# A change to a kernel

A Trainium2 kernel in raw Bass. Each change is traced through the code before it is run; then its result is given, and at the end why.

## The inputs

The reference program's inputs, by name, type and shape:

~~~text
L0_attn_x: float32 [1, 1024, 256]
L0_attn_W_q: float32 [256, 256]
L0_attn_W_kv: float32 [256, 256]
L0_attn_W_o: float32 [256, 256]
L0_ffn_ln1_w: float32 [256]
L0_ffn_ln2_w: float32 [256]
L0_ffn_Wq: float32 [256, 256]
L0_ffn_Wk: float32 [256, 256]
L0_ffn_Wv: float32 [256, 256]
L0_ffn_Wo: float32 [256, 256]
L0_ffn_A: float32 [256, 16]
L0_ffn_B: float32 [16, 1024]
L0_ffn_W_in_base: float32 [1024, 256]
L0_ffn_W_up_base: float32 [1024, 256]
L0_ffn_W_down: float32 [256, 1024]
~~~

## The kernel

This version passes the check below. Parts that the changes do not touch are left out, as marked.

~~~python
from contextlib import ExitStack
import concourse.bass as bass
import numpy as np
from concourse import mybir
P = 128
S = 1024
D = 256
H = 16
HD = D // H
F = 1024
R = 16
NT = S // P
NI = D // P
NF = F // P
BANK = 512
NC = S // BANK
HPH = P // HD
G = 4
NG = H // G
VW = 32
SLOTS = 6
KROWS = SLOTS * HD
MROWS = 3
# ... lines 24 to 37 left out
C_DFT, C_IDFT, C_IDENT, C_TRI, C_ONES, C_LATER, C_BLOCK, C_MASK, C_END = (
    0, 128, 256, 384, 512, 640, 768, 776, 776 + S)
def constants():
    n, k = np.arange(HD)[:, None], np.arange(1, HD // 2)[None, :]
    angle = 2 * np.pi * n * k / HD
    dft = np.zeros((HD, HD))
    dft[:, 0] = 1 / np.sqrt(HD)
    dft[:, 1:HD // 2] = np.cos(angle) * np.sqrt(2 / HD)
    dft[:, HD // 2] = (-1.0) ** n[:, 0] / np.sqrt(HD)
    dft[:, HD // 2 + 1:] = -np.sin(angle) * np.sqrt(2 / HD)
# ... lines 48 to 53 left out
    c[:, C_DFT:C_DFT + P] = np.kron(np.eye(HPH), dft)
# ... lines 55 to 60 left out
    c[:, C_MASK + S - P:C_MASK + S] = np.where(np.triu(np.ones((P, P)), 1) > 0, LOWEST, 0)
    return c
def attention_steps():
    return [(c, b, max(0, b * P - c * BANK)) for c in range(NC) for b in range((c + 1) * BANK // P)]
# ... lines 65 to 70 left out
CHUNKS = [score_chunks(c) for c in range(NC)]
NU = NG * NC
QT = BANK // P
RING = 3
PRING = 6
TURN_AFTER = 3
def ring_uses():
    uses = []
    for u in range(NU):
        for n in range(len(CHUNKS[u % NC])):
# ... lines 81 to 87 left out
def attention_order():
# ... lines 89 to 93 left out
    use = m = step = tile = 0
    never = float("inf")
    while step < NG * NSTEP:
# ... lines 97 to 102 left out
        elif m < 2 * NG * NSTEP:
            g, n = divmod(m // 2, NSTEP)
            if m < PRING or (m - PRING) // 2 in weighed:
                at_pair = max(landed.get(g * NC + STEPS[n][0], never), exp_done.get(m - 2, 0))
        if 2 * step + 1 in exp_done:
            at_weigh = max(exp_done[2 * step + 1], pv_free if STEPS[step % NSTEP][1] == 0 else 0)
        _, _, kind = min((max(pe, at), rank, kind) for rank, (at, kind) in enumerate(
            ((at_use, RING_USE), (at_pair, PAIR), (at_weigh, WEIGH), (at_values, VALUES))))
        if kind == RING_USE:
# ... lines 112 to 116 left out
            else:
                u, n = USES[use]
                keys = CHUNKS[u % NC][n][3]
                pe = max(pe, at_use) + keys * 0.42
                dve = max(dve, pe + handoff) + 70 + keys * 1.04
                if n == len(CHUNKS[u % NC]) - 1:
# ... lines 123 to 150 left out
PROJECTIONS = [(hf, c, w) for hf in range(NI) for c in range(NC) for w in range(2)]
FIRST_TURN = NG * NSTEP - 7
# ... lines 153 to 155 left out
class Counted:
    def __init__(self, sem):
        self.sem, self.value = sem, 0
    def mark(self, ins, by=1):
        ins.then_inc(self.sem, by)
        self.value += by
        return self.value
def seq_preln_kernel(nc, x, wq, wkv, wo_t, ln, fwq_t, fwk_t, fwv, fwo, a, b, win_t, wup_t,
                     wdown_t, consts, out):
    with ExitStack() as ctx:
        def sb(name, shape, dt=F32):
            return ctx.enter_context(nc.sbuf_tensor(name, shape, dt))
        def sem(name):
            return ctx.enter_context(nc.semaphore(name))
        def next_base():
            return -(-nc.sbuf_base // ALIGNED) * ALIGNED
        class Region:
            def __init__(self, name, columns):
                self.base = next_base()
                self.all, self.at = sb(name, [P, columns]), 0
# ... lines 176 to 188 left out
        def placed(name, shape, base, offset=0):
            return nc.alloc_sbuf_tensor_at(name, shape, F32R, offset=base + offset)
        spread = nc.dram_tensor("spread", (2, 3, NG, HD, G * S), BF16, kind="Internal").ap()
# ... lines 192 to 196 left out
        cst = sb("cst", [P, C_END])
        dft, idft = cst[:, C_DFT:C_DFT + P], cst[:, C_IDFT:C_IDFT + P]
        ident, tri = cst[:, C_IDENT:C_IDENT + P], cst[:, C_TRI:C_TRI + P]
        ones = cst[:, C_ONES:C_ONES + P]
        x_sb = region_b.take(NT, D)
        w_q = region_a.take(NI, D)
        w_kv = region_a.take(NI, D)
        w_o = region_a.take(NI, D)
# ... lines 205 to 207 left out
        f_o = region_a.take(NI, D)
        a_sb = sb("a_sb", [P, NI, R])
        lnw = sb("lnw", [P, 2, NI])
        spec_w = region_a.take(NI, 2 * D)
        spec_o = region_a.take(NI, D)
        m_sb = sb("m_sb", [P, NI, R])
        m_block = sb("m_block", [P, NI, HPH, R])
        w_u = sb("w_u", [P, NI, D + R])
        stats = sb("stats", [P, NT, 6])
        mv = sb("mv", [P, NT, 2])
# ... lines 218 to 223 stand in the diff
        ss = sb("ss", [P, 2, 2 * H])
        norm = sb("norm", [P, 2, 2 * H])
        inv_norm = sb("inv_norm", [P, 2, 2 * H])
        qkn = region_a.take(2, 2 * D)
        kv_sum = region_b.take(NT, D)
        prod = region_d.take(2, D)
        cross = region_d.take(2, 2, H, HD // 2)
        prod_t = region_d.take(2, D)
        x1 = region_d.take(2, D)
        stats2 = sb("stats2", [P, 2, 6])
        mv2 = sb("mv2", [P, 2, 2])
        vars2 = sb("vars2", [P, 2, 2])
        stds2 = sb("stds2", [P, 2, 2])
        scales = sb("scales", [P, 2, 2])
        u = region_d.take(2, D)
        h0 = region_d.take(2, D)
        base = sb("base", [P, NT, D])
        ut_base, u_t = next_base(), sb("u_t", [P, NI, S])
        part = [[region_c.take(3, S, dt=BF16) for hf in range(NI)] for w in range(2)]
        rest = sb("rest", [P, 2, BANK])
        q_base, q_stack = next_base(), sb("q_stack", [P, H, S], BF16)
        k_base, k_stack = next_base(), sb("k_stack", [P, H, S], BF16)
        vals_base, vals = next_base(), sb("vals", [P, NT, H, VW])
        ha = sb("ha", [P, NT, R])
        probs = region_a.again().take(PRING, 2, BANK)
        ident_b, later_b = sb("ident_b", [P, P], BF16), sb("later_b", [P, P], BF16)
        junk = sb("junk", [P, RING, BANK], BF16)
        mpart = sb("mpart", [P, 2, NC, QT, G])
        mrest = sb("mrest", [P, QT, G])
        mparts = sb("mparts", [P, 2, QT, MROWS, G], BF16)
        mrows = sb("mrows", [MROWS * G, 2, BANK], BF16)
        o_t = region_b.again().take(NG, S)
        linv = sb("linv", [P, 2, H])
        onorm = sb("onorm", [P, 2, H, R])
        attn_a = sb("attn_a", [P, NT, R])
        tanh_a = sb("tanh_a", [P, NT, R])
        mod_h = sb("mod_h", [P, NT, R])
        region_e.again()
        mod_rest = onorm[:, 0, 0:NT, :]
        mod_parts = region_e.take(NT, SLOTS, R, dt=BF16)
        mod_t = region_e.take(S, dt=BF16)[0:KROWS, :]
        region_d.again()
        b_sb, b_rest = region_d.take(F)[0:R, :], region_d.take(F)[0:R, :]
        b_parts = region_d.take(3, F, dt=BF16)[0:R, :, :]
        b_stack = region_d.take(F, dt=BF16)[0:KROWS, :]
        region_c.again()
        w_in, w_up, w_down = region_c.take(NI, F), region_c.take(NI, F), region_c.take(NF, D)
        W = 4 * NI * F
        w_in_lo = placed("w_in_lo", [P, NI, F], region_c.base)
        w_up_lo = placed("w_up_lo", [P, NI, F], region_c.base, W)
        w_down_lo = placed("w_down_lo", [P, NF, D], region_c.base, 2 * W)
# ... lines 275 to 277 left out
        w_up_hi = placed("w_up_hi", [P, NI, F], k_base)
        u_hi = placed("u_hi", [P, NI, S], q_base, group_bytes)
        w_down_hi = placed("w_down_hi", [P, NF, D], k_base, group_bytes)
        H_BYTES = 4 * 2 * S
        places = [(region_a.base, 0), (region_a.base, H_BYTES), (region_a.base, 2 * H_BYTES),
                  (q_base, 2 * group_bytes), (q_base, 3 * group_bytes),
                  (k_base, 2 * group_bytes), (k_base, 3 * group_bytes), (vals_base, 0)]
        hidden = [placed(f"hidden{f}", [P, 2, S], *places[f]) for f in range(NF)]
        gate = vals[:, NT // 2:, :, :].rearrange("p t h v -> p (t h v)").rearrange("p (n m) -> p n m", m=BANK)
        y_sb = region_b.again().take(NT, D)
        bank = [ctx.enter_context(nc.psum_tensor(f"bank{n}", [P, BANK], F32)) for n in range(4, 7)]
        pair = [ctx.enter_context(nc.psum_tensor(f"pair{n}", [P, 2, BANK], F32)) for n in range(2)]
# ... lines 290 to 297 stand in the diff
        stored = sem("stored")
        pe_spec, pe_speco, pe_m, pe_wu = sem("pe_spec"), sem("pe_speco"), sem("pe_m"), sem("pe_wu")
        pe_xt, pe_qk, pe_cum, pe_pt, pe_y, pe_ut = (sem(f"pe_{n}") for n in ("xt", "qk", "cum", "pt", "y", "ut"))
        pe_proj, pe_vals = sem("pe_proj"), sem("pe_vals")
        pe_ring, pe_pair, pe_pv = sem("pe_ring"), sem("pe_pair"), sem("pe_pv")
        pe_ot, pe_modt, pe_gate, pe_up, pe_down = (sem(f"pe_{n}") for n in ("ot", "modt", "gate", "up", "down"))
        spec_ready, speco_ready, m_ready, mblock_ready, wu_ready = (
            sem(n) for n in ("spec_ready", "speco_ready", "m_ready", "mblock_ready", "wu_ready"))
        xn_ready, xt_ready, sq_ready, kvn_ready, qn_ready, sum_ready = (
# ... lines 307 to 312 stand in the diff
        var_ready, std_ready, ss_ready, norm_ready, var2_ready, std2_ready = (
            sem(n) for n in ("var_ready", "std_ready", "ss_ready", "norm_ready", "var2_ready", "std2_ready"))
        ring_read, exp_ready, masks_ready, maxp_ready, ot_ready = (
            sem(n) for n in ("ring_read", "exp_ready", "masks_ready", "maxp_ready", "ot_ready"))
        lsum_read, attn_ready, tanh_ready, mod_ready, modt_ready = (
            sem(n) for n in ("lsum_read", "attn_ready", "tanh_ready", "mod_ready", "modt_ready"))
        bparts_ready, wsplit_ready, mparts_ready = sem("bparts_ready"), sem("wsplit_ready"), sem("mparts_ready")
        silu_ready, gated, high_ready, hid_ready, y_ready = (
            sem(n) for n in ("silu_ready", "gated", "high_ready", "hid_ready", "y_ready"))
# ... lines 322 to 340 stand in the diff
                        src = spread[w, part0:part0 + (slots if w else 1), g]
                        sp.dma_start(stack[slot * HD:(slot + slots) * HD, g * G:(g + 1) * G, :],
                                     src.broadcast_to([slots, HD, G * S])).then_inc(stacked[g], 16)
            for n, (hf, c, w) in enumerate(PROJECTIONS):
                sp.wait_ge(part1, n + 1)
                sp.wait_ge(part2, n + 1)
                sp.wait_ge(part3, n + 1)
                sp.dma_start(
# ... lines 349 to 351 left out
                if n == 2 * NC - 1:
                    sp.wait_ge(parts_out[0], 16 * 2 * NC)
                    load_stacks(0)
                    load_stacks(1)
            for un in range(NU):
                g, c = divmod(un, NC)
                sp.wait_ge(ring_read, UNIT_READY[un])
                sp.dma_start(q_stack[KROWS:KROWS + MROWS, g * G:(g + 1) * G, c * BANK:(c + 1) * BANK],
                             mrows[:, un % 2, :]).then_inc(max_landed[un], 16)
                if un < 2:
                    sp.wait_ge(parts_out[1], 16 * 2 * NC)
                    load_stacks(NG // NI + un)
                if un == 1:
                    sp.wait_ge(base_ready, NT)
                    sp.wait_ge(pe_ut, NT)
                    sp.dma_start(b_sb, b).then_inc(ld_b, 16)
                    for dst, src in ((w_in, win_t), (w_up, wup_t), (w_down, wdown_t)):
                        sp.dma_start(dst[:, :, :], rows(src)).then_inc(ld_mlp, 16)
                if un == 4:
                    sp.wait_ge(bparts_ready, 2)
                    for slot in range(SLOTS):
                        sp.dma_start(b_stack[slot * R:(slot + 1) * R, :], b_parts[:, K_PART[slot], :])\
                            .then_inc(b_stacked, 16)
            for t in range(NT):
                sp.wait_ge(y_ready, t + 1)
                sp.dma_start(out[t * P:(t + 1) * P, :], y_sb[:, t, :]).then_inc(stored, 16)
# ... lines 378 to 400 stand in the diff
                    for j in range(NI):
                        last = nc.tensor.matmul(b8[7][:, i * D + j * P:i * D + (j + 1) * P],
                                                f_v[:, j, i * P:(i + 1) * P], m_block[:, j, :, :],
                                                start=True, stop=True)
# ... lines 405 to 410 stand in the diff
                    last = nc.tensor.transpose(PSUM_T[:, i * P:(i + 1) * P], xn[:, t % 2, i * P:(i + 1) * P], ident)
                last.then_inc(pe_xt, 1)
            def project_qk(t):
                if t == 0:
                    pe.wait_ge(spec_ready, NI)
                pe.wait_ge(xt_ready, t + 1)
                if t >= 2:
                    pe.wait_ge(qn_ready, t - 1)
                for i in range(NI):
                    last = nc.tensor.matmul(PSUM_QK[t % 2], xn_t[:, t % 2, i * P:(i + 1) * P], spec_w[:, i, :],
                                            start=(i == 0), stop=(i == NI - 1))
                last.then_inc(pe_qk, 1)
# ... lines 423 to 431 left out
            def turn_prod(t):
                pe.wait_ge(prod_ready, t + 1)
                if t == 0:
                    pe.wait_ge(spec_ready, NI)
                if t >= 1:
                    pe.wait_ge(pt_ready, t)
                for i in range(NI):
                    last = nc.tensor.transpose(PSUM_PT[:, i * P:(i + 1) * P], prod[:, t % 2, i * P:(i + 1) * P], ident)
                last.then_inc(pe_pt, 1)
            def project_o(t):
                pe.wait_ge(pt_ready, t + 1)
                if t == 0:
                    pe.wait_ge(speco_ready, 1)
                if t >= 1:
                    pe.wait_ge(x1_ready, t)
                for i in range(NI):
                    last = nc.tensor.matmul(PSUM_Y[:, 0:D], prod_t[:, t % 2, i * P:(i + 1) * P], spec_o[:, i, :],
                                            start=(i == 0), stop=(i == NI - 1))
                last.then_inc(pe_y, 1)
            def turn_u(t):
# ... lines 452 to 454 left out
                for i in range(NI):
                    last = nc.tensor.transpose(PSUM_UT[:, i * P:(i + 1) * P], u[:, t % 2, i * P:(i + 1) * P], ident)
                last.then_inc(pe_ut, 1)
            def project_part(n):
# ... lines 459 to 470 left out
                for i in range(NI):
                    last = nc.tensor.matmul(b8[n % 4], weights[:, i, hf * P:(hf + 1) * P],
                                            u_t[:, i, c * BANK:(c + 1) * BANK],
                                            start=(i == 0), stop=(i == NI - 1))
                last.then_inc(pe_proj, 1)
            for n in range(NT + 4):
                if 0 <= n - 3 < NT:
# ... lines 478 to 488 stand in the diff
                if 0 <= n - 1 < NT:
                    cumulate(n - 1)
                if 0 <= n - (NT + 4 - 1 - EARLY) < EARLY:
                    project_part(n - (NT + 4 - 1 - EARLY))
            for n in range(EARLY, 2 * NC * NI):
                project_part(n)
            def values(t):
                if t == 0:
                    pe.wait_ge(wu_ready, 2 * NI)
                    pe.wait_ge(rest1, 2 * NI * NC)
                if t >= 3:
                    pe.wait_ge(vals_ready, 2 * (t - 2))
                for i in range(NI):
                    last = nc.tensor.matmul(VALUE_BANKS[t % 3][:, 0:D + R], u_t[:, i, t * P:(t + 1) * P], w_u[:, i, :],
                                            start=(i == 0), stop=(i == NI - 1))
                last.then_inc(pe_vals, 1)
            def use_ring(use):
# ... lines 506 to 508 left out
                if n is None:
                    pe.wait_ge(maxp_ready, u + 1)
                    for i in range(QT):
                        last = nc.tensor.matmul(bank[use % RING][0:MROWS * G, i * P:(i + 1) * P],
                                                mparts[:, u % 2, i, :, :], ident_b[:, :], start=True, stop=True)
                    last.then_inc(pe_ring, 1)
                    return
                j, i, k, keys = CHUNKS[u % NC][n]
                h = u // NC * G + j
                if u % NC == 0 and n == 0:
                    pe.wait_ge(stacked[u // NC], 16 * STACK_LOADS)
# ... lines 520 to 522 left out
            def score_pair(m):
                (g, n), d = divmod(m // 2, NSTEP), m % 2
                c, b, q0 = STEPS[n]
                if d == 0 and b == 0:
                    pe.wait_ge(max_landed[g * NC + c], 16)
                if m >= 2:
                    pe.wait_ge(exp_ready, m - 1)
                for e in range(2):
                    h = g * G + 2 * d + e
                    last = nc.tensor.matmul(pair[m % 2][:, e, 0:BANK - q0],
# ... lines 533 to 535 left out
                    if b * P >= c * BANK:
                        last = nc.tensor.matmul(pair[m % 2][:, e, 0:P], ident_b[:, :], later_b[:, :],
                                                start=False, stop=True)
                last.then_inc(pe_pair, 1)
            def weigh(g, n):
# ... lines 541 to 543 left out
                if b == 0 and g * NC + c >= 1:
                    pe.wait_ge(ot_ready, g * NC + c)
                for j in range(G):
                    last = nc.tensor.matmul(pv[j * VW:(j + 1) * VW, q0:BANK], vals[:, b, g * G + j, :],
# ... lines 548 to 550 left out
                last.then_inc(pe_pv, 1)
            def turn_o(t):
                pe.wait_ge(ot_ready, NC * (NG - 1) + t // QT + 1)
                if t == 0:
                    pe.wait_ge(ring_read, len(USES))
                if t >= 2:
                    pe.wait_ge(lsum_read, t - 1)
                for g in range(NG):
                    last = nc.tensor.transpose(bank[t % 2][:, g * P:(g + 1) * P], o_t[:, g, t * P:(t + 1) * P], ident)
                last.then_inc(pe_ot, 1)
            def turn_mod(c):
                pe.wait_ge(mparts_ready, c + 1)
                if c >= 1:
                    pe.wait_ge(modt_ready, c)
                for t in range(QT):
                    last = nc.tensor.matmul(bank[2][0:KROWS, t * P:(t + 1) * P], mod_parts[:, c * QT + t, :, :],
                                            ident_b[:, :], start=True, stop=True)
                last.then_inc(pe_modt, 1)
            pe.wait_ge(masks_ready, 2)
            for kind, n in ORDER:
# ... lines 571 to 579 left out
                else:
                    weigh(*divmod(n, NSTEP))
                    if 0 <= n - FIRST_TURN < QT:
                        turn_o(n - FIRST_TURN)
            def product(out, w_hi, w_lo, f, c, stop):
                cols, toks = slice(f * P, (f + 1) * P), slice(c * BANK, (c + 1) * BANK)
                passes = [(w_hi, u_hi), (w_lo, u_hi), (w_hi, u_lo)]
                for i in range(NI):
                    for k, (w, act) in enumerate(passes):
                        last = nc.tensor.matmul(out, w[:, i, cols], act[:, i, toks], start=(i == 0 and k == 0),
                                                stop=(stop and i == NI - 1 and k == len(passes) - 1))
                return last
            def gate_product(n):
                c, f = divmod(n, NF)
                if n >= 2:
                    pe.wait_ge(silu_ready, n - 1)
                product(b8[n % 2], w_in_hi, w_in_lo, f, c, False)
                pe.wait_ge(modt_ready, c + 1)
                nc.tensor.matmul(b8[n % 2], b_stack[:, f * P:(f + 1) * P], mod_t[:, c * BANK:(c + 1) * BANK],
# ... lines 599 to 621 stand in the diff
            for t in range(NT):
                pe.wait_ge(hid_ready, (t // QT + 1) * NF)
                if t >= 4:
                    pe.wait_ge(y_ready, t - 3)
                toks = slice(t * P, (t + 1) * P)
                for f in range(NF):
                    for k, (part_h, w) in enumerate(((0, w_down_hi), (1, w_down_hi), (0, w_down_lo))):
                        last = nc.tensor.matmul(b8[4 + t % 4][:, 0:D], hidden[f][:, part_h, toks], w[:, f, :],
                                                start=(f == 0 and k == 0), stop=(f == NF - 1 and k == 2))
                last.then_inc(pe_down, 1)
        def read_pv(act, k):
            g, c = divmod(k, NC)
            done = g * NSTEP + sum(cc <= c for cc, _, _ in STEPS)
            act.wait_ge(pe_pv, done)
# ... lines 636 to 648 stand in the diff
                    act.wait_ge(pe_qk, t - 1)
                nc.scalar.copy(xn_t[:, t % 2, :], PSUM_T[:, 0:D]).then_inc(xt_ready, 1)
            def square(t):
                act.wait_ge(pe_qk, t + 1)
                if t >= 2:
                    act.wait_ge(ss_ready, t - 1)
                nc.scalar.activation(sq[:, t % 2, :], PSUM_QK[t % 2], ACT.Square).then_inc(sq_ready, 1)
            def read_pt(t):
# ... lines 657 to 659 left out
                nc.scalar.copy(prod_t[:, t % 2, :], PSUM_PT[:, 0:D]).then_inc(pt_ready, 1)
            def read_ut(t):
                act.wait_ge(pe_ut, t + 1)
                nc.scalar.copy(u_t[:, :, t * P:(t + 1) * P],
                               PSUM_UT[:, 0:D].rearrange("p (n m) -> p n m", n=NI)).then_inc(ut_ready, 1)
            def first_part(n):
                hf, c, w = PROJECTIONS[n]
                act.wait_ge(pe_proj, n + 1)
# ... lines 668 to 673 stand in the diff
                    nc.scalar.activation(norm[:, (n - 1) % 2, :], ss[:, (n - 1) % 2, :], ACT.Sqrt)\
# ... lines 675 to 689 stand in the diff
                        nc.scalar.activation(w_u[:, i, 0:D], b8[7][:, i * D:(i + 1) * D], ACT.Copy,
                                             scale=lnw[:, 0, i:i + 1]).then_inc(wu_ready, 1)
                        nc.scalar.activation(w_u[:, i, D:D + R], a_sb[:, i, :], ACT.Copy,
                                             scale=lnw[:, 1, i:i + 1]).then_inc(wu_ready, 1)
                if 0 <= n - 2 < NT:
                    read_pt(n - 2)
                if n == NT + 2:
                    first_part(0)
            for n in range(1, 2 * NC * NI):
                first_part(n)
            for t in range(NT):
                act.wait_ge(pe_vals, t + 1)
                nc.scalar.copy(vals[:, t, :, 0:R], VALUE_BANKS[t % 3][:, 0:D].rearrange("p (h r) -> p h r", h=H))\
                    .then_inc(vals_ready, 1)
                nc.scalar.copy(ha[:, t, :], VALUE_BANKS[t % 3][:, D:D + R]).then_inc(vals_ready, 1)
            def tanh(c):
                toks = slice(c * QT, (c + 1) * QT)
                act.wait_ge(attn_ready, (c + 1) * QT)
                nc.scalar.activation(tanh_a[:, toks, :], attn_a[:, toks, :], ACT.Tanh).then_inc(tanh_ready, 1)
            def read_modt(c):
                act.wait_ge(pe_modt, c + 1)
                nc.scalar.copy(mod_t[:, c * BANK:(c + 1) * BANK], bank[2][0:KROWS, :]).then_inc(modt_ready, 1)
            def high(n):
                c, f = divmod(n, NF)
                act.wait_ge(gated, n + 1)
                nc.scalar.copy(hidden[f][:, 0, c * BANK:(c + 1) * BANK], gate[:, n % 4, :]).then_inc(high_ready, 1)
            for m in range(2 * NG * NSTEP):
# ... lines 717 to 722 left out
                nc.scalar.activation(probs[:, m % PRING, :, 0:columns], pair[m % 2][:, :, 0:columns],
                                     ACT.Exp, scale=HD ** -0.5).then_inc(exp_ready, 1)
                if m == 2 * NG * NSTEP - 2:
                    tanh(0)
            read_pv(act, NG * NC - 1)
            read_modt(0)
            tanh(1)
            for n in range(NF * NC):
# ... lines 731 to 733 left out
                nc.scalar.activation(gate[:, n % 4, :], b8[n % 2], ACT.Silu).then_inc(silu_ready, 1)
# ... lines 735 to 738 left out
            high(NF * NC - 1)
        @block.gpsimd
        def _(pool):
            nc.gpsimd.memset(k_stack[KROWS:KROWS + MROWS, :, :], -1.0).then_inc(pool_set, 1)
            pool.wait_ge(pool_set, 1)
            nc.gpsimd.memset(vals[:, :, :, R:VW], 1.0).then_inc(pool_set, 1)
            pool.wait_ge(ld_ln, 16)
            pool.wait_ge(ld_attn, 80)
            for w in (f_q, f_k):
                for i in range(NI):
                    nc.gpsimd.tensor_scalar(w[:, i, :], w[:, i, :], lnw[:, 0, i:i + 1], None, ALU.mult)\
                        .then_inc(scaled_attn, 1)
            for t in range(NT + 2):
                if t < NT - 1:
# ... lines 753 to 755 left out
                    else:
                        pool.wait_ge(sum_ready, t)
                        nc.gpsimd.tensor_tensor(kv_sum[:, t + 1, :], kv_sum[:, t, :], qkn[:, t % 2, D:2 * D],
                                                ALU.add).then_inc(sum_ready, 1)
                if t >= 2:
                    k = t - 2
                    pool.wait_ge(u_ready, k + 1)
                    nc.gpsimd.tensor_scalar(h0[:, k % 2, :], x1[:, k % 2, :], mv2[:, k % 2, 0:1], scales[:, k % 2, 0:1],
                                            ALU.subtract, ALU.mult).then_inc(pool_done, 1)
                    pool.wait_ge(pool_done, k + 1)
                    nc.gpsimd.tensor_tensor(base[:, k, :], x1[:, k % 2, :], h0[:, k % 2, :], ALU.add)\
                        .then_inc(base_ready, 1)
            for n in range(2 * NI * NC):
# ... lines 769 to 772 left out
                nc.gpsimd.tensor_tensor(part[w][hf][:, 2, cols], rest[:, n % 2, :], part[w][hf][:, 1, cols],
                                        ALU.subtract).then_inc(part3, 1)
            steps = Counted(pool_steps)
            pool.wait_ge(ld_b, 16)
            pool.wait_ge(pool_steps, steps.mark(nc.gpsimd.tensor_copy(b_parts[:, 0, :], b_sb)))
            pool.wait_ge(pool_steps, steps.mark(
                nc.gpsimd.tensor_tensor(b_rest, b_sb, b_parts[:, 0, :], ALU.subtract)))
            pool.wait_ge(pool_steps, steps.mark(nc.gpsimd.tensor_copy(b_parts[:, 1, :], b_rest)))
            nc.gpsimd.tensor_tensor(b_parts[:, 2, :], b_rest, b_parts[:, 1, :], ALU.subtract).then_inc(bparts_ready, 2)
            pool.wait_ge(ld_mlp, 48)
            for w in (w_in, w_up):
                for i in range(NI):
                    v = steps.mark(nc.gpsimd.tensor_scalar(w[:, i, :], w[:, i, :], lnw[:, 1, i:i + 1], None, ALU.mult))
            pool.wait_ge(pool_steps, v)
            for group, whole, high, low in ((0, w_in, w_in_hi, w_in_lo), (0, w_up, w_up_hi, w_up_lo),
# ... lines 788 to 790 left out
                nc.gpsimd.tensor_tensor(low[:, :, :], whole[:, :, :], high[:, :, :].bitcast(F32), ALU.subtract)\
                    .then_inc(wsplit_ready, 1)
        @block.vector
        def _(dve):
# ... lines 795 to 797 left out
            dve.wait_ge(ld_x, 16)
            for t in range(NT):
                v = done.mark(nc.vector.bn_stats(stats[:, t, :], x_sb[:, t, :]))
            need(v)
            for t in range(NT):
                v = done.mark(nc.vector.bn_aggr(mv[:, t, :], stats[:, t, :]))
            need(v)
# ... lines 805 to 815 stand in the diff
                for j in range(NI):
                    ins = nc.vector.tensor_tensor(
                        m_block[:, j, :, :], m_sb[:, j, :].unsqueeze(1).broadcast_to([P, HPH, R]),
                        cst[:, C_BLOCK:C_BLOCK + HPH].unsqueeze(2).broadcast_to([P, HPH, R]), ALU.mult)
                ins.then_inc(mblock_ready, 1)
            def energy(t):
                dve.wait_ge(sq_ready, t + 1)
                nc.vector.tensor_reduce(
                    ss[:, t % 2, :], sq[:, t % 2, :].rearrange("p (h s) -> p h s", s=HD), AX.X, ALU.add)\
                    .then_inc(ss_ready, 1)
            def unit(t):
# ... lines 827 to 831 left out
                for half, made in ((1, kvn_ready), (0, qn_ready)):
                    nc.vector.tensor_tensor(
# ... lines 834 to 836 left out
                        ALU.mult).then_inc(made, 1)
            def multiply(t):
# ... lines 839 to 845 left out
                v = done.mark(nc.vector.tensor_tensor(prod[:, t % 2, :], qkn[:, t % 2, 0:D], PSUM_C[:, 0:D], ALU.mult))
                for e in range(2):
                    w = done.mark(nc.vector.tensor_tensor(cross[:, t % 2, e, :, :], q[:, :, e, :], c[:, :, 1 - e, :],
                                                          ALU.mult))
                need(v)
                v = done.mark(nc.vector.tensor_tensor(o[:, :, 0, 1:], o[:, :, 0, 1:], o[:, :, 1, 1:], ALU.subtract))
                need(v)
                nc.vector.tensor_tensor(o[:, :, 1, 1:], cross[:, t % 2, 0, :, 1:], cross[:, t % 2, 1, :, 1:],
                                        ALU.add).then_inc(prod_ready, 1)
            def norms(t):
# ... lines 856 to 860 left out
                nc.vector.tensor_tensor(x1[:, p, :], x_sb[:, t, :], PSUM_Y[:, 0:D], ALU.add).then_inc(x1_ready, 1)
                dve.wait_ge(x1_ready, t + 1)
                need(done.mark(nc.vector.bn_stats(stats2[:, p, :], x1[:, p, :])))
                need(done.mark(nc.vector.bn_aggr(mv2[:, p, :], stats2[:, p, :])))
                v = done.mark(nc.vector.tensor_scalar(vars2[:, p, 0:1], mv2[:, p, 1:2], LN_EPS, None, ALU.add))
                nc.vector.tensor_scalar(vars2[:, p, 1:2], mv2[:, p, 1:2], 1 + RMS_EPS, LN_EPS * RMS_EPS, ALU.mult,
                                        ALU.add).then_inc(var2_ready, 1)
            def norm_u(t):
                p = t % 2
                dve.wait_ge(std2_ready, t + 1)
# ... lines 871 to 877 stand in the diff
                if 0 <= n - 2 < NT:
                    multiply(n - 2)
                if 0 <= n - 1 < NT:
# ... lines 881 to 889 stand in the diff
                        nc.vector.tensor_copy(dst[:, :], src).then_inc(masks_ready, 1)
                if 0 <= n - 3 < NT:
                    norm_u(n - 3)
            for n in range(2 * NI * NC):
                hf, c, w = PROJECTIONS[n]
                dve.wait_ge(part1, n + 1)
                if n >= 2:
                    dve.wait_ge(part3, n - 1)
                nc.vector.tensor_tensor(rest[:, n % 2, :], b8[n % 4], part[w][hf][:, 0, c * BANK:(c + 1) * BANK],
                                        ALU.subtract).then_inc(rest1, 1)
                dve.wait_ge(rest1, n + 1)
                nc.vector.tensor_copy(part[w][hf][:, 1, c * BANK:(c + 1) * BANK], rest[:, n % 2, :]).then_inc(part2, 1)
            def maxima(use):
                u, n = USES[use]
                j, i, k, keys = CHUNKS[u % NC][n]
# ... lines 905 to 907 left out
                mask = C_MASK + S - (i + 1) * P + k * BANK
                nc.vector.tensor_tensor_reduce(junk[:, use % RING, 0:keys], bank[use % RING][:, 0:keys],
                                               cst[:, mask:mask + keys], 1.0, LOWEST, ALU.add, ALU.max,
                                               mpart[:, u % 2, k, i % QT, j:j + 1]).then_inc(ring_read, 1)
            def split_max(u, use):
                p, full = u % 2, mpart[:, u % 2, 0, :, :]
                dve.wait_ge(ring_read, use + 1)
                if u >= 2:
                    dve.wait_ge(pe_ring, UNIT_READY[u - 2])
                if u % NC:
                    need(done.mark(nc.vector.tensor_tensor(full, full, mpart[:, p, 1, :, :], ALU.max)))
                need(done.mark(nc.vector.tensor_copy(mparts[:, p, :, 0, :], full)))
                need(done.mark(nc.vector.tensor_tensor(mrest[:, :, :], full, mparts[:, p, :, 0, :], ALU.subtract)))
# ... lines 921 to 926 stand in the diff
                    if of >= 2:
                        dve.wait_ge(max_landed[of - 2], 16)
                    nc.vector.tensor_copy(mrows[:, of % 2, :], bank[use % RING][0:MROWS * G, :])\
                        .then_inc(ring_read, 1)
                else:
                    maxima(use)
                    if n == len(CHUNKS[of % NC]) - 1:
                        split_max(of, use)
            def by_token(t):
                o = bank[t % 2][:, :].rearrange("p (h v) -> p h v", v=VW)
                dve.wait_ge(pe_ot, t + 1)
                need(done.mark(nc.vector.reciprocal(linv[:, t % 2, :], o[:, :, R])))
                nc.vector.tensor_tensor(onorm[:, t % 2, :, :], o[:, :, 0:R],
                                        linv[:, t % 2, :].unsqueeze(2).broadcast_to([P, H, R]), ALU.mult)\
                    .then_inc(lsum_read, 1)
                dve.wait_ge(lsum_read, t + 1)
                nc.vector.tensor_reduce(attn_a[:, t, :], onorm[:, t % 2, :, :].rearrange("p h r -> p r h"),
                                        AX.X, ALU.add).then_inc(attn_ready, 1)
            def modulate(c):
                toks = slice(c * QT, (c + 1) * QT)
                m, rest_m, parts = mod_h[:, toks, :], mod_rest[:, toks, :], mod_parts[:, toks, :, :]
                def spread_part(src, first, slots):
                    return done.mark(nc.vector.tensor_copy(parts[:, :, first:first + slots, :],
                                                           src.unsqueeze(2).broadcast_to([P, QT, slots, R])))
                dve.wait_ge(tanh_ready, c + 1)
                need(done.mark(nc.vector.scalar_tensor_tensor(m, tanh_a[:, toks, :], MOD_SCALE, ha[:, toks, :],
                                                              ALU.mult, ALU.mult)))
                need(spread_part(m, 0, 3))
                need(done.mark(nc.vector.tensor_tensor(rest_m, m, parts[:, :, 0, :], ALU.subtract)))
                need(spread_part(rest_m, 3, 2))
                nc.vector.tensor_tensor(parts[:, :, 5, :], rest_m, parts[:, :, 3, :], ALU.subtract)\
                    .then_inc(mparts_ready, 1)
            dve.wait_ge(vals_ready, 2 * NT)
            for c in range(NC):
                for t in range(c * QT, (c + 1) * QT):
                    by_token(t)
                modulate(c)
            def low(n):
                c, f = divmod(n, NF)
                toks = slice(c * BANK, (c + 1) * BANK)
                dve.wait_ge(high_ready, n + 1)
                nc.vector.tensor_tensor(hidden[f][:, 1, toks], gate[:, n % 4, :], hidden[f][:, 0, toks].bitcast(F32),
                                        ALU.subtract).then_inc(hid_ready, 1)
# ... lines 970 to 976 stand in the diff
            dve.wait_ge(base_ready, NT)
            for t in range(NT):
                dve.wait_ge(pe_down, t + 1)
                nc.vector.tensor_tensor(y_sb[:, t, :], b8[4 + t % 4][:, 0:D], base[:, t, :], ALU.add).then_inc(y_ready, 1)
def by_row_of_head(w):
    return np.asarray(w).reshape(NG, G, HD, D).transpose(3, 0, 2, 1).reshape(D, D)
def kernel(L0_attn_x, L0_attn_W_q, L0_attn_W_kv, L0_attn_W_o, L0_ffn_ln1_w, L0_ffn_ln2_w, L0_ffn_Wq, L0_ffn_Wk,
           L0_ffn_Wv, L0_ffn_Wo, L0_ffn_A, L0_ffn_B, L0_ffn_W_in_base, L0_ffn_W_up_base, L0_ffn_W_down):
    from concourse import bacc
    from concourse.bass_utils import run_bass_kernel_spmd
    nc = bacc.Bacc("TRN2", target_bir_lowering=False, num_devices=1)
    arrays = {
        "x": np.asarray(L0_attn_x).reshape(S, D),
# ... lines 990 to 992 left out
        "ln": np.stack([np.asarray(w).reshape(NI, P) for w in (L0_ffn_ln1_w, L0_ffn_ln2_w)]).transpose(2, 0, 1),
# ... lines 994 to 1002 left out
        "consts": constants(),
# ... lines 1004 to 1010 left out
~~~

## The check

Each version is built for the chip and then run in the instruction-level simulator with its race detector on. The run must end, and the outputs must be finite and agree with the reference within bounds. A version can fail by a data race, a semaphore race, a deadlock, NaN or inf, wrong values, a read of memory that it has not written, or a refusal by the build. The simulator fills memory that was never written with NaN and refuses most reads of bytes that still belong to an earlier tile. The race detector takes semaphore waits and drains, with what follows from them, as order. Queue order serves between TensorE's matmuls and transposes, except in the row-tile case below; on another engine it does not order a compute instruction's write after an earlier compute instruction's read, whatever the distance. It also counts as data races, when nothing orders them, two engines on one PSUM bank and 32-partition quadrant, reads included; two matmuls from different row tiles of one tiling mode into one bank and quadrant; and two Pool instructions in which different Q7 cores both read or both write the same 16 partitions, the cores being counted from each operand's start partition. A wait on an engine's compute instruction covers its earlier compute instructions. Most reads of SBUF or PSUM bytes last written under another tensor's name are refused, padding included.

## Change 1, to the kernel above

~~~diff
--- before.py
+++ after.py
@@ -218,6 +218,7 @@
         veps = sb("veps", [P, NT])
         std = sb("std", [P, NT])
         rstd = sb("rstd", [P, NT])
+        bias = sb("bias", [P, NT])
         xn = region_d.take(2, D)
         xn_t = region_d.take(2, D)
         sq = region_a.take(2, 2 * D)
@@ -290,8 +291,8 @@
         pv = ctx.enter_context(nc.psum_tensor("pv", [P, BANK], F32))
         b8 = [pair[0][:, 0, :], pair[0][:, 1, :], pair[1][:, 0, :], pair[1][:, 1, :],
               bank[0][:, :], bank[1][:, :], bank[2][:, :], pv[:, :]]
-        ld_x, ld_cst, ld_spec, ld_attn, ld_ln, ld_mlp, ld_b, b_stacked = (
-            sem(f"ld_{n}") for n in ("x", "cst", "spec", "attn", "ln", "mlp", "b", "b_stacked"))
+        ld_x, ld_mask, ld_cst, ld_spec, ld_attn, ld_ln, ld_mlp, ld_b, b_stacked = (
+            sem(f"ld_{n}") for n in ("x", "mask", "cst", "spec", "attn", "ln", "mlp", "b", "b_stacked"))
         parts_out = [sem(f"parts_out{n}") for n in range(NI)]
         stacked = [sem(f"stacked{n}") for n in range(NG)]
         max_landed = [sem(f"max_landed{n}") for n in range(NU)]
@@ -307,6 +308,7 @@
             sem(n) for n in ("xn_ready", "xt_ready", "sq_ready", "kvn_ready", "qn_ready", "sum_ready"))
         prod_ready, pt_ready, x1_ready, u_ready, base_ready, ut_ready = (
             sem(n) for n in ("prod_ready", "pt_ready", "x1_ready", "u_ready", "base_ready", "ut_ready"))
+        bias_ready = sem("bias_ready")
         scaled_attn, scaled_mlp, pool_set = sem("scaled_attn"), sem("scaled_mlp"), sem("pool_set")
         part1, rest1, part2, part3 = (sem(n) for n in ("part1", "rest1", "part2", "part3"))
         vals_ready = sem("vals_ready")
@@ -322,19 +324,20 @@
         dve_done = sem("dve_done")
         pool_done, pool_steps = sem("pool_done"), sem("pool_steps")
         block = ctx.enter_context(nc.Block())
-        VALUE_BANKS = (b8[7], b8[0], b8[1])
+        VALUE_BANKS, UP_BANKS = (b8[7], b8[0], b8[1]), (b8[2], b8[3], b8[7])
         PSUM_T, PSUM_QK, PSUM_C, PSUM_PT, PSUM_Y, PSUM_UT = b8[0], (b8[1], b8[2]), b8[3], b8[4], b8[5], b8[6]
         @block.sync
         def _(sp):
             def rows(w):
                 return w.rearrange("(n p) m -> p n m", p=P)
             sp.dma_start(x_sb[:, :, :], rows(x)).then_inc(ld_x, 16)
-            sp.dma_start(cst[:, :], consts).then_inc(ld_cst, 16)
+            sp.dma_start(cst[:, 0:C_MASK], consts[:, 0:C_MASK]).then_inc(ld_cst, 16)
             for dst, src in ((w_q, wq), (w_kv, wkv), (w_o, wo_t)):
                 sp.dma_start(dst[:, :, :], rows(src)).then_inc(ld_spec, 16)
             sp.dma_start(lnw[:, :, :], ln).then_inc(ld_ln, 16)
             for dst, src in ((f_q, fwq_t), (f_k, fwk_t), (f_v, fwv), (f_o, fwo), (a_sb, a)):
                 sp.dma_start(dst[:, :, :], rows(src)).then_inc(ld_attn, 16)
+            sp.dma_start(cst[:, C_MASK:], consts[:, C_MASK:]).then_inc(ld_mask, 16)
             def load_stacks(g):
                 for w, stack in enumerate((q_stack, k_stack)):
                     for slot, slots, part0 in SLOT_RUNS[w]:
@@ -378,23 +381,24 @@
             sp.wait_ge(stored, 16 * NT)
         @block.tensor
         def _(pe):
-            pe.wait_ge(ld_cst, 16)
-            pe.wait_ge(ld_spec, 48)
-            for i in range(NI):
-                for w, src in enumerate((w_q, w_kv)):
+            def spectral_weights():
+                pe.wait_ge(ld_spec, 48)
+                for i in range(NI):
+                    for w, src in enumerate((w_q, w_kv)):
+                        for o in range(NI):
+                            last = nc.tensor.matmul(b8[4 + i][:, w * D + o * P:w * D + (o + 1) * P],
+                                                    src[:, o, i * P:(i + 1) * P], dft, start=True, stop=True)
+                    last.then_inc(pe_spec, 1)
+                for o in range(NI):
+                    last = nc.tensor.matmul(b8[6][:, o * D:(o + 1) * D], idft, w_o[:, o, :], start=True, stop=True)
+                last.then_inc(pe_speco, 1)
+            def m_weights():
+                pe.wait_ge(ld_attn, 80)
+                for j in range(NI):
                     for o in range(NI):
-                        last = nc.tensor.matmul(b8[4 + i][:, w * D + o * P:w * D + (o + 1) * P],
-                                                src[:, o, i * P:(i + 1) * P], dft, start=True, stop=True)
-                last.then_inc(pe_spec, 1)
-            for o in range(NI):
-                last = nc.tensor.matmul(b8[6][:, o * D:(o + 1) * D], idft, w_o[:, o, :], start=True, stop=True)
-            last.then_inc(pe_speco, 1)
-            pe.wait_ge(ld_attn, 80)
-            for j in range(NI):
-                for o in range(NI):
-                    last = nc.tensor.matmul(b8[7][:, j * R:(j + 1) * R], f_o[:, o, j * P:(j + 1) * P], a_sb[:, o, :],
-                                            start=(o == 0), stop=(o == NI - 1))
-            last.then_inc(pe_m, 1)
+                        last = nc.tensor.matmul(b8[7][:, j * R:(j + 1) * R], f_o[:, o, j * P:(j + 1) * P], a_sb[:, o, :],
+                                                start=(o == 0), stop=(o == NI - 1))
+                last.then_inc(pe_m, 1)
             def value_weights():
                 pe.wait_ge(mblock_ready, 1)
                 for i in range(NI):
@@ -405,6 +409,8 @@
                 last.then_inc(pe_wu, 1)
             def turn_x(t):
                 pe.wait_ge(xn_ready, t + 1)
+                if t == 0:
+                    pe.wait_ge(ld_cst, 16)
                 if t >= 1:
                     pe.wait_ge(xt_ready, t)
                 for i in range(NI):
@@ -478,11 +484,15 @@
                     project_o(n - 3)
                 if n < NT:
                     turn_x(n)
+                if n == 0:
+                    spectral_weights()
                 if 0 <= n - 4 < NT:
                     turn_u(n - 4)
                 if n < NT:
                     project_qk(n)
-                if n == 1:
+                if n == 0:
+                    m_weights()
+                if n == 2:
                     value_weights()
                 if 0 <= n - 2 < NT:
                     turn_prod(n - 2)
@@ -599,23 +609,26 @@
                                  start=False, stop=True).then_inc(pe_gate, 1)
             def up_product(n):
                 c, f = divmod(n, NF)
-                if n >= 2:
-                    pe.wait_ge(gated, n - 1)
-                product(b8[2 + n % 2], w_up_hi, w_up_lo, f, c, True).then_inc(pe_up, 1)
+                if n == 2:
+                    pe.wait_ge(ot_ready, NG * NC)
+                if n >= 3:
+                    pe.wait_ge(gated, n - 2)
+                product(UP_BANKS[n % 3], w_up_hi, w_up_lo, f, c, True).then_inc(pe_up, 1)
             pe.wait_ge(wsplit_ready, 3)
             pe.wait_ge(b_stacked, 16 * SLOTS)
             pe.wait_ge(exp_ready, 2 * NG * NSTEP)
+            up_product(0)
+            turn_mod(0)
+            turn_o(QT)
+            turn_o(QT + 1)
+            up_product(1)
+            turn_o(QT + 2)
+            turn_o(QT + 3)
             for n in range(NF * NC):
-                up_product(n)
-                if n == 0:
-                    turn_mod(0)
-                    turn_o(QT)
-                    turn_o(QT + 1)
                 gate_product(n)
-                if n == 0:
-                    turn_o(QT + 2)
-                    turn_o(QT + 3)
-                if n == 3:
+                if n + 2 < NF * NC:
+                    up_product(n + 2)
+                if n == 2:
                     turn_mod(1)
             pe.wait_ge(wsplit_ready, 4)
             pe.wait_ge(modt_ready, NC)
@@ -636,13 +649,22 @@
             nc.scalar.copy(o_t[:, g, c * BANK:(c + 1) * BANK], pv[:, :]).then_inc(ot_ready, 1)
         @block.scalar
         def _(act):
-            for i in range(NI):
-                act.wait_ge(pe_spec, i + 1)
-                nc.scalar.copy(spec_w[:, i, :], b8[4 + i]).then_inc(spec_ready, 1)
-            act.wait_ge(pe_speco, 1)
-            nc.scalar.copy(spec_o[:, :, :], b8[6].rearrange("p (n m) -> p n m", n=NI)).then_inc(speco_ready, 1)
-            act.wait_ge(pe_m, 1)
-            nc.scalar.copy(m_sb[:, :, :], b8[7][:, 0:NI * R].rearrange("p (n r) -> p n r", n=NI)).then_inc(m_ready, 1)
+            def read_weights():
+                for i in range(NI):
+                    act.wait_ge(pe_spec, i + 1)
+                    nc.scalar.copy(spec_w[:, i, :], b8[4 + i]).then_inc(spec_ready, 1)
+                act.wait_ge(pe_speco, 1)
+                nc.scalar.copy(spec_o[:, :, :], b8[6].rearrange("p (n m) -> p n m", n=NI)).then_inc(speco_ready, 1)
+            def read_m():
+                act.wait_ge(pe_m, 1)
+                nc.scalar.copy(m_sb[:, :, :], b8[7][:, 0:NI * R].rearrange("p (n r) -> p n r", n=NI)).then_inc(m_ready, 1)
+            def normalize(t):
+                if t >= 2:
+                    act.wait_ge(pe_xt, t - 1)
+                if t == 0:
+                    act.wait_ge(bias_ready, 1)
+                nc.scalar.activation(xn[:, t % 2, :], x_sb[:, t, :], ACT.Identity, bias=bias[:, t:t + 1],
+                                     scale=rstd[:, t:t + 1]).then_inc(xn_ready, 1)
             def read_xt(t):
                 act.wait_ge(pe_xt, t + 1)
                 if t >= 2:
@@ -668,6 +690,7 @@
                 nc.scalar.copy(part[w][hf][:, 0, c * BANK:(c + 1) * BANK], b8[n % 4]).then_inc(part1, 1)
             act.wait_ge(var_ready, 1)
             nc.scalar.activation(std[:, :], veps[:, :], ACT.Sqrt).then_inc(std_ready, 1)
+            normalize(0)
             for n in range(NT + 4):
                 if 0 <= n - 1 < NT:
                     act.wait_ge(ss_ready, n)
@@ -675,15 +698,21 @@
                         .then_inc(norm_ready, 1)
                 if n < NT:
                     read_xt(n)
+                if n == 0:
+                    read_weights()
                 if 0 <= n - 4 < NT:
                     read_ut(n - 4)
                 if n < NT:
                     square(n)
+                if n == 0:
+                    read_m()
+                if n + 1 < NT:
+                    normalize(n + 1)
                 if 0 <= n - 3 < NT:
                     act.wait_ge(var2_ready, n - 2)
                     nc.scalar.activation(stds2[:, (n - 3) % 2, :], vars2[:, (n - 3) % 2, :], ACT.Sqrt)\
                         .then_inc(std2_ready, 1)
-                if n == 2:
+                if n == 3:
                     act.wait_ge(pe_wu, 1)
                     act.wait_ge(ld_ln, 16)
                     for i in range(NI):
@@ -805,11 +834,8 @@
             nc.vector.tensor_scalar(veps[:, :], mv[:, :, 1], LN_EPS, None, ALU.add).then_inc(var_ready, 1)
             dve.wait_ge(std_ready, 1)
             need(done.mark(nc.vector.reciprocal(rstd[:, :], std[:, :])))
-            def normalize(t):
-                if t >= 2:
-                    dve.wait_ge(pe_xt, t - 1)
-                nc.vector.tensor_scalar(xn[:, t % 2, :], x_sb[:, t, :], mv[:, t, 0:1], rstd[:, t:t + 1],
-                                        ALU.subtract, ALU.mult).then_inc(xn_ready, 1)
+            nc.vector.scalar_tensor_tensor(bias[:, :], mv[:, :, 0], -1.0, rstd[:, :], ALU.mult, ALU.mult)\
+                .then_inc(bias_ready, 1)
             def spread_m():
                 dve.wait_ge(m_ready, 1)
                 dve.wait_ge(ld_cst, 16)
@@ -871,7 +897,6 @@
                 need(done.mark(nc.vector.reciprocal(scales[:, p, :], stds2[:, p, :])))
                 nc.vector.tensor_scalar(u[:, p, :], x1[:, p, :], mv2[:, p, 0:1], scales[:, p, 1:2], ALU.subtract, ALU.mult)\
                     .then_inc(u_ready, 1)
-            normalize(0)
             for n in range(NT + 4):
                 if 0 <= n - 1 < NT:
                     energy(n - 1)
@@ -881,9 +906,7 @@
                     unit(n - 1)
                 if 0 <= n - 3 < NT:
                     norms(n - 3)
-                if n + 1 < NT:
-                    normalize(n + 1)
-                if n == 0:
+                if n == 1:
                     spread_m()
                 if n == 5:
                     for dst, src in ((ident_b, ident), (later_b, cst[:, C_LATER:C_LATER + P])):
@@ -921,6 +944,7 @@
                 need(done.mark(nc.vector.tensor_copy(mparts[:, p, :, 1, :], mrest[:, :, :])))
                 nc.vector.tensor_tensor(mparts[:, p, :, 2, :], mrest[:, :, :], mparts[:, p, :, 1, :], ALU.subtract)\
                     .then_inc(maxp_ready, 1)
+            dve.wait_ge(ld_mask, 16)
             for use, (of, n) in enumerate(USES):
                 if n is None:
                     dve.wait_ge(pe_ring, use + 1)
@@ -970,7 +994,7 @@
             for n in range(NF * NC):
                 dve.wait_ge(silu_ready, n + 1)
                 dve.wait_ge(pe_up, n + 1)
-                nc.vector.tensor_tensor(gate[:, n % 4, :], gate[:, n % 4, :], b8[2 + n % 2], ALU.mult).then_inc(gated, 1)
+                nc.vector.tensor_tensor(gate[:, n % 4, :], gate[:, n % 4, :], UP_BANKS[n % 3], ALU.mult).then_inc(gated, 1)
                 if n >= 1:
                     low(n - 1)
             low(NF * NC - 1)
~~~

### Trace

1. The diff in order.
- `bias` [P, NT] in SBUF.
- Semaphores `ld_mask` and `bias_ready`.
- `UP_BANKS = (b8[2], b8[3], b8[7])`.
- The `cst` load is split at C_MASK, and the mask columns are loaded last.
- The PE weight products become `spectral_weights()` (b8[4..6]) and `m_weights()` (b8[7]), called at n == 0. The `ld_cst` wait moves into `turn_x(0)`. `value_weights` (b8[7]) moves to n == 2.
- `up_product` goes over three banks with new waits, and the PE tail is reordered with up two ahead. `turn_mod(1)` moves to n == 2.
- ACT gets `read_weights`, `read_m` and `normalize`; `w_u` moves to n == 3.
- DVE loses `normalize` and gains the `bias` instruction. `spread_m` moves to n == 1, and a `ld_mask` wait is added.
- The gate multiply reads `UP_BANKS[n % 3]`.

2. `bias` and `normalize`. DVE runs `need(...)` on the reciprocal into `rstd`, then writes bias = mean * -1.0 * rstd with `.then_inc(bias_ready, 1)`. ACT waits `bias_ready` 1 at t == 0, and that wait covers DVE's earlier instructions, `ld_x` among them. Identity with scale rstd and that bias gives (x - mean) * rstd. For t = 2, `pe_xt` >= 1 closes the write of slot 0 over the read by `turn_x(0)`; t = 7 waits for 6, the count after `turn_x(5)`. The operands are all SBUF fp32, and a [P, 1] bias and scale are legal for ScalarE.

3. Constants. C_BLOCK = 768 lies below C_MASK = 776, so `spread_m`, the identity, `tri` and `later` are in the first load. `turn_x(0)` waits `ld_cst` 16 before `spectral_weights` reads `dft`. `maxima` reads the mask columns behind `dve.wait_ge(ld_mask, 16)`. No early reader is left without a wait.

4. Could startup stall? PE at n = 0: `turn_x(0)`, spectral, `project_qk(0)` (spec_ready 2, xt_ready 1), `m_weights`. ACT: `normalize(0)`, `read_xt(0)`, `read_weights`, `square(0)`, `read_m`, `normalize(1)`. Each ACT wait on PE names a PE item issued before PE needs the answer. DVE at n = 1 runs `energy(0)`, `unit(0)` and then `spread_m`, which needs m_ready from ACT's n = 0. PE's `value_weights` at n = 2 needs mblock_ready, and ACT's n = 3 read needs pe_wu. The order advances.

5. Startup banks. b8[4] is rewritten by `turn_prod(0)` behind spec_ready 2. b8[5] is rewritten by `project_o(0)` behind speco_ready 1, which covers ACT's earlier spec copies. b8[6] is rewritten by `turn_u(0)`, after PE has waited for speco_ready. b8[7] goes m, then value weights behind mblock_ready (DVE waited m_ready), then `values(0)` behind wu_ready 4. All are ordered.

6. ACT now reads `x_sb` (region_b), which `o_t` later overlays from ACT. Is that write-after-read ordered? Each read raises xn_ready, PE waits for it in `turn_x`, and `read_pv` waits `pe_pv`, which PE raises much later. The chain closes it.

7. The PE tail, for a stall. up(0), `turn_mod(0)`, `turn_o(4)`, `turn_o(5)`, up(1), `turn_o(6)`, `turn_o(7)`, gate(0), up(2). `turn_o(4)` needs ot_ready 2*3+1+1 = 8, raised by ACT's last `read_pv`. gate(0) needs modt_ready 1, from `read_modt(0)`. up(2) needs ot_ready 8, so pv has been read before b8[7] is written. DVE reaches the gate multiplies after `modulate(1)`, whose `turn_o` inputs are all issued before gate(0).
`turn_mod(1)` comes after up(4), which waits gated 2, and gate(2), which waits silu_ready 1. Formerly it came after gate(3) (silu_ready 2) and up(3) (gated 2). gated 2 already implies two silus, so the new place asks ACT for nothing later than before. Part of ACT's loop is left out.

8. Reuse inside the up loop. up(k) overwrites the bank of up(k-3), whose reader is multiply k-3, the (k-2)-th `gated`. `pe.wait_ge(gated, n - 2)` matches: up(3) waits 1, up(8) waits 6, up(15) waits 13. The DVE side reads `UP_BANKS[n % 3]`, the same index. The loop is right within itself.

9. Who else uses b8[7] afterwards? The down products write `b8[4 + t % 4][:, 0:D]`, so t = 3 writes b8[7]. Formerly up used only b8[2] and b8[3], disjoint from b8[4..7]. Now n = 2, 5, 8, 11, 14 use b8[7]. The last reader is DVE's multiply 14, which makes gated 15. What orders that read before down t = 3?

10. PE's waits up to that point:
- up(15): gated 13, covering multiply 12.
- gate(14): silu_ready 13. gate(15): silu_ready 14, covering silu 13.
- `wsplit_ready` 4: Pool's weight split, which is no gate multiply. `modt_ready` 2: the modulation transposes.
- Down t = 3: `pe.wait_ge(hid_ready, (t // QT + 1) * NF)` is hid_ready 8, i.e. `low(7)`.
- `if t >= 4` keeps y_ready from applying at t = 3.

None reaches gated 15. Multiply 14 itself waits for silu_ready 15, whereas PE has required only 14. The waits left out ahead of silu 13 on ACT cannot need multiply 14, which comes after silu 14. Hid_ready 16 is waited for only at t = 4, after t = 3 has been issued.

11. Does distance help? Down t = 0..2 put 72 matmuls between, so the bytes will probably have been read in time. The detector takes semaphore waits as order, and queue order on PE says nothing about DVE's read. Both touch b8[7] on all four quadrants, columns 0 to 255 overlapping. The Trainium skill's PSUM page asks that PSUM be guarded by semaphore per bank and quadrant, and it counts a TensorE write against a VectorE read as a collision. The other down banks, b8[4..6], were released by waits on `ring_read`, `lsum_read` and `modt_ready`, so only t = 3 is exposed.

12. Weighing. Startup, bias, mask and the three-bank rotation close. The handover of b8[7] from multiply 14 to down t = 3 has no ordering wait on any schedule. Values would likely be right by timing, and nothing found earlier stalls or reads unwritten bytes. The forecast is a data race on the pv bank.

Verdict before the run: it fails with a data race (chance of passing: 4 in 100).

### Result

The version failed with a data race.

~~~text
PsumBankConflict: PSUM bank conflict (core 0): PE WRITE(pv) and the earlier DVE READ(pv) both use PSUM bank 7, partitions 0-31, and nothing orders them: the earlier instruction is DVE instruction #657 and engine PE is only synchronized with DVE instructions through #653.
Prior Instruction I-3914 : DVE TensorTensor wait:S[pe_up]>=15 out=[dt.float32@vals_set+3072:[[4096, 128], [1, 512]]] in=[dt.float32@vals_set+3072:[[4096, 128], [1, 512]], dt.float32@pv_set:[[512, 128], [1, 512]]] op=AluOpType.mult  update:S[gated]++1
Current Instruction I-1955 :  PE Matmult wait:S[hid_ready]>=8 out=[dt.float32@pv_set:[[512, 128], [1, 256]]] in=[dt.float32r@w_down_hi_56_set:[[2048, 128], [1, 256]], dt.float32r@hidden0_57_set+384:[[2048, 128], [1, 128]]] start_tensor_calc=True stop_tensor_calc=False tile_size=(128, 128) tile_position=(0, 0) 
~~~

## Trying a fix

Steps 9 and 10 found this. I-3914, DVE #657, is multiply 14 reading `pv`; I-1955 is the first matmul of down t = 3. `gated` 13 ends at multiply 12, #653, with `low(11)`, multiply 13 and `low(12)` between. A wait for `gated` 15 is missing.

~~~diff
--- before.py
+++ after.py
@@ -635,4 +635,6 @@
             for t in range(NT):
                 pe.wait_ge(hid_ready, (t // QT + 1) * NF)
+                if t == 3:
+                    pe.wait_ge(gated, NF * NC - 1)
                 if t >= 4:
                     pe.wait_ge(y_ready, t - 3)
~~~

`NF * NC - 1` is 15, the count that multiply 14 raises, so its read of `pv` comes before the write of down t = 3. Every up and gate product is issued before this wait, so it cannot stall. The increment of multiply 15 follows the counted ones on DVE, as with the waits in `up_product`. Later down tiles wait for `y_ready`. What remains is a fault shown only after t = 3, or wrong values. Chance of passing: 93 in 100.

The patched version passed the check.

The run confirms that the missing order before down t = 3 was the only fault the check finds, though the patched version was not run on a chip. The patch cures it: `gated` 15 is exactly the count that multiply 14 raises. It gives up the freedom of down t = 3 to start on `hid_ready` 8 before that multiply, and keeps the three up banks and the rest of the change. That the new wait cannot stall rests also on ACT lines left out of the print, around the silus and `high`; the passing run bears it out. No other printed place needs mending.

## Why change 1 failed

The rule that decides the case is in the check's text: two engines on one PSUM bank and quadrant need an order between them. The Trainium skill's PSUM page calls such accesses at the same time a hardware collision, so a chip is exposed when the timings meet. Before the change, up products used `b8[2 + n % 2]`, and the last reader of pv was `read_pv`, which `turn_o` covers through `ot_ready` 8.

The trace in hindsight. Steps 9 and 10 decided it, and they hold.

Step 11 is false where it says b8[4..6] "were released by waits on `ring_read`, `lsum_read` and `modt_ready`". PE's highest `lsum_read` wait is 6, in `turn_o(7)`. The last readers of b8[4] and b8[5], `by_token(6)` and `by_token(7)`, make it 7 and 8. They are covered by later DVE signals such as `mparts_ready` 2 and `hid_ready` 8. The conclusion that only t = 3 is exposed stands.

Step 7's progress claim rested partly on ACT lines left out; the patched version, which keeps that order, supports it by passing.

To carry over. When a rotation gains a PSUM bank, find the next phase that writes that bank and check that its write is ordered after the rotation's last reader, by a wait of its own or through other waits. The last reuse wait inside the rotation need not reach that reader.
